# A change to a kernel

A Trainium2 kernel in Tile for eight cores. Each change is traced through the code before it is run; then its result is given, and at the end why.

## The inputs

From the reference program:

~~~python
kernel_name = 'mk_hybrid_d1_jaxref_r8_67dea5'
~~~

The reference program's inputs, by name, type and shape, before any split over the cores:

~~~text
L0_attn_a_x: bfloat16 [8, 512, 128]
L0_attn_a_Wi: bfloat16 [128, 512]
L0_attn_a_bi: bfloat16 [512]
L0_attn_a_Wx: bfloat16 [256, 384]
L0_attn_a_bx: bfloat16 [384]
L0_attn_a_Wdt: bfloat16 [64, 256]
L0_attn_a_bdt: bfloat16 [256]
L0_attn_a_A_log: bfloat16 [256, 64]
L0_attn_a_Dp: bfloat16 [256]
L0_attn_a_Wo: bfloat16 [256, 128]
L0_attn_a_bo: bfloat16 [128]
L0_attn_a_gamma: bfloat16 [128]
L0_attn_a_beta: bfloat16 [128]
L0_attn_b_Lambda_re: bfloat16 [64]
L0_attn_b_Lambda_im: bfloat16 [64]
L0_attn_b_B: bfloat16 [64, 128, 2]
L0_attn_b_C: bfloat16 [128, 64, 2]
L0_attn_b_D: bfloat16 [128]
L0_attn_b_log_step: bfloat16 [64, 1]
L0_ffn_Wg: bfloat16 [128, 8]
L0_ffn_W1: bfloat16 [8, 128, 256]
L0_ffn_W2: bfloat16 [8, 128, 256]
L0_ffn_W3: bfloat16 [8, 256, 128]
~~~

## The kernel

This version passes the check below. Parts that the changes do not touch are left out, as marked.

~~~python
import math
import concourse.bass as bass
import concourse.tile as tile
from concourse import mybir
BF = mybir.dt.bfloat16
FP16 = mybir.dt.float16
F32 = mybir.dt.float32
ALU = mybir.AluOpType
# ... lines 9 to 15 stand in the diff
def input_shard_spec():
    return {"L0_attn_a_x": (("core_a", "core_b", "hbm"), None, None)}
def kernel(tc, ins, outs):
    nc = tc.nc
    V, S, P, T, SY = nc.vector, nc.scalar, nc.gpsimd, nc.tensor, nc.sync
    g = {k[3:]: v for k, v in ins.items()}
    out = outs[0]
    from contextlib import ExitStack
    with ExitStack() as es, nc.allow_non_contiguous_dma(reason="small parameter loads"):
# ... lines 25 to 210 stand in the diff
        wg = ct([128, NE], BF, "wg")
        bsb = ct([128, 2 * D], BF, "bsb")
        csb = ct([128, 2 * NS], BF, "csb")
# ... lines 214 to 287 stand in the diff
            V.memset(COS[:, 0:1], 1.0)
            V.memset(SIN[:, 0:1], 0.0)
            cc = ct([128, 10, 2], F32, "s5_cc")
            V.tensor_copy(out=cc[:, 0, :], in_=cs[:])
            ln_ = 1
            for k in range(9):
                ck, sk = cc[:, k, 0:1], cc[:, k, 1:2]
                n_ = ln_
                t1 = wk.tile([128, 256], F32, name="s5t")
                V.tensor_scalar(out=t1[:, :n_], in0=SIN[:, :n_], scalar1=sk, scalar2=None, op0=ALU.mult)
                V.scalar_tensor_tensor(out=COS[:, n_:2 * n_], in0=COS[:, :n_], scalar=ck, in1=t1[:, :n_], op0=ALU.mult, op1=ALU.subtract)
                t2 = wk.tile([128, 256], F32, name="s5t")
                V.tensor_scalar(out=t2[:, :n_], in0=COS[:, :n_], scalar1=sk, scalar2=None, op0=ALU.mult)
                V.scalar_tensor_tensor(out=SIN[:, n_:2 * n_], in0=SIN[:, :n_], scalar=ck, in1=t2[:, :n_], op0=ALU.mult, op1=ALU.add)
                t3 = wk.tile([128, 1], F32, name="s5s")
                V.tensor_tensor(out=t3[:], in0=sk, in1=sk, op=ALU.mult)
                V.scalar_tensor_tensor(out=cc[:, k + 1, 0:1], in0=ck, scalar=ck, in1=t3[:], op0=ALU.mult, op1=ALU.subtract)
                V.scalar_tensor_tensor(out=cc[:, k + 1, 1:2], in0=ck, scalar=2.0, in1=sk, op0=ALU.mult, op1=ALU.mult)
                ln_ *= 2
            fre, fim, nr, ni, den, t_ = sm("fre"), sm("fim"), sm("nr"), sm("ni"), sm("den"), sm("t_")
            lim = sm("lim")
            V.tensor_copy(out=lim[:], in_=lp[:, 1:2])
            V.tensor_scalar(out=nr[:], in0=cs[:, 0:1], scalar1=rho[:], scalar2=-1.0, op0=ALU.mult, op1=ALU.add)
            V.tensor_tensor(out=ni[:], in0=cs[:, 1:2], in1=rho[:], op=ALU.mult)
            V.tensor_tensor(out=den[:], in0=lre[:], in1=lre[:], op=ALU.mult)
            V.scalar_tensor_tensor(out=den[:], in0=lim[:], scalar=lim[:], in1=den[:], op0=ALU.mult, op1=ALU.add)
            V.reciprocal(out=den[:], in_=den[:])
            V.tensor_tensor(out=t_[:], in0=ni[:], in1=lim[:], op=ALU.mult)
            V.scalar_tensor_tensor(out=fre[:], in0=nr[:], scalar=lre[:], in1=t_[:], op0=ALU.mult, op1=ALU.add)
            V.tensor_tensor(out=fre[:], in0=fre[:], in1=den[:], op=ALU.mult)
            V.tensor_tensor(out=t_[:], in0=nr[:], in1=lim[:], op=ALU.mult)
            V.scalar_tensor_tensor(out=fim[:], in0=ni[:], scalar=lre[:], in1=t_[:], op0=ALU.mult, op1=ALU.subtract)
            V.tensor_tensor(out=fim[:], in0=fim[:], in1=den[:], op=ALU.mult)
            co = ct([128, 4], F32, "s5_co")
            for ps_, cols in ((slice(0, 64), (fre, (fim, -1.0), fim, fre)), (slice(64, 128), (fim, fre, (fre, -1.0), fim))):
                for j, it in enumerate(cols):
                    if isinstance(it, tuple):
                        V.tensor_scalar(out=co[ps_, j:j + 1], in0=it[0][ps_, :], scalar1=it[1], scalar2=None, op0=ALU.mult)
                    else:
                        V.tensor_copy(out=co[ps_, j:j + 1], in_=it[ps_, :])
            b3 = bsb[:].rearrange("p (h r) -> p h r", r=2)
            bbT = ct([128, 2, 128], F32, "bbT")
            psbb = mm_ps([128, 2, 128])
            for j in range(2):
                t1 = wk.tile([128, D], F32, name="s5b")
                bb = wk.tile([128, D], F32, name="s5bb")
                V.tensor_scalar(out=t1[:], in0=b3[:, :, 0], scalar1=co[:, 2 * j:2 * j + 1], scalar2=None, op0=ALU.mult)
                V.scalar_tensor_tensor(out=bb[:], in0=b3[:, :, 1], scalar=co[:, 2 * j + 1:2 * j + 2], in1=t1[:], op0=ALU.mult, op1=ALU.add)
                T.transpose(psbb[:, j, :], bb[:], identf[:])
            V.tensor_copy(out=bbT[:], in_=psbb[:])
            c3 = csb[:].rearrange("h (p r) -> h p r", r=2)
            c2 = ct([128, 2, 2, NS], F32, "c2")
            V.tensor_copy(out=c2[:, 0, 0, :], in_=c3[:, :, 0])
            V.tensor_scalar(out=c2[:, 0, 1, :], in0=c3[:, :, 1], scalar1=-1.0, scalar2=None, op0=ALU.mult)
            V.tensor_copy(out=c2[:, 1, 0, :], in_=c2[:, 0, 1, :])
            V.tensor_scalar(out=c2[:, 1, 1, :], in0=c3[:, :, 0], scalar1=-1.0, scalar2=None, op0=ALU.mult)
            ccT = ct([128, 2, 128], F32, "ccT")
            pscc = mm_ps([128, 2, 128])
            for j in range(2):
                T.transpose(pscc[:, j, :], c2[:, j].rearrange("p a n -> p (a n)"), identf[:])
            V.tensor_copy(out=ccT[:], in_=pscc[:])
            dgD = ct([128, 128], F32, "dgD")
            V.tensor_scalar(out=dgD[:], in0=identf[:], scalar1=dvec[:], scalar2=None, op0=ALU.mult)
            rho_t = ct([128, CT], F32, "rho_t")
            V.memset(rho_t[:], 1.0)
            V.tensor_scalar(out=rho_t[:], in0=rho_t[:], scalar1=rho[:], scalar2=None, op0=ALU.mult)
            return COS, SIN, bbT, ccT, dgD, rho_t
        def bstats(x_in):
            st = wk.tile([128, 6], F32, name="ln_st1")
            mv = xp.tile([128, 2], F32, name="ln_mv1")
            V.bn_stats(out=st[:], in_=x_in)
            V.bn_aggr(out=mv[:], in_=st[:])
            return mv
        def rstd(mv):
            lv = wk.tile([128, 1], F32, name="ln_lv1")
            rs = xp.tile([128, 1], F32, name="ln_rs1")
            S.activation(out=lv[:], in_=mv[:, 1:2], func=ACT.Ln, bias=eps[:])
            S.activation(out=rs[:], in_=lv[:], func=ACT.Exp, scale=-0.5)
            return rs
# ... lines 367 to 373 stand in the diff
            T.matmul(pz[:], onesf[:], borf[:], start=True, stop=False)
            for h in range(2):
                T.matmul(pz[:], yT[:, h, :], wof[:, h, :], start=False, stop=(h == 1))
            z = xp.tile([128, D], F32, name="z")
            V.tensor_tensor(out=z[:], in0=pz[:], in1=xn[:, c, :], op=ALU.add)
            X[c, "z"], X[c, "zmv"] = z, bstats(z[:])
        def st_x1(c):
            z, mv = X[c, "z"], X[c, "zmv"]
            rs = rstd(mv)
            zn = wk.tile([128, D], F32, name="zn")
            V.tensor_scalar(out=zn[:], in0=z[:], scalar1=mv[:, 0:1], scalar2=rs[:], op0=ALU.subtract, op1=ALU.mult)
            V.tensor_tensor(out=zn[:], in0=zn[:], in1=gam[:], op=ALU.mult)
            x1 = xp.tile([128, D], F32, name="x1")
            V.tensor_tensor(out=x1[:], in0=zn[:], in1=xb[:, c, :], op=ALU.add)
            X[c, 1], X[c, "mv1"] = x1, bstats(x1[:])
        def st_gate(c, k):
            x_in, mv = X[c, k], X[c, f"mv{k}"]
            rs = rstd(mv)
            xf = wk.tile([128, D], F32, name="xf")
            V.tensor_scalar(out=xf[:], in0=x_in[:], scalar1=mv[:, 0:1], scalar2=rs[:], op0=ALU.subtract, op1=ALU.mult)
            pst = mm_ps([128, 128])
            T.transpose(pst[:], xf[:], identf[:])
            xh = xp.tile([128, 128], FP16, name="xh")
            xl = xp.tile([128, 128], FP16, name="xl")
            V.tensor_copy(out=xh[:], in_=pst[:])
            V.tensor_tensor(out=xl[:], in0=pst[:], in1=xh[:], op=ALU.subtract)
            psl = mm_ps([128, NE])
            T.matmul(psl[:], xh[:], wg[:], start=True, stop=False)
            T.matmul(psl[:], xl[:], wg[:], start=False, stop=True)
            lg = xp.tile([128, NE], F32, name="lg")
            V.tensor_copy(out=lg[:], in_=psl[:])
            m8 = xp.tile([128, 8], F32, name="m8")
            V.max(out=m8[:], in_=lg[:])
            nm = xp.tile([128, 1], F32, name="nm")
            V.tensor_scalar(out=nm[:], in0=m8[:, 0:1], scalar1=-1.0, scalar2=None, op0=ALU.mult)
            X[c, k, "f"] = (xh, xl, lg, m8, nm)
        def st_w(c, k):
            xh, xl, lg, m8, nm = X[c, k, "f"]
            ex = wk.tile([128, NE], F32, name="ex")
            S.activation(out=ex[:], in_=lg[:], func=ACT.Exp, bias=nm[:])
            em = wk.tile([128, NE], F32, name="em")
            V.scalar_tensor_tensor(out=em[:], in0=lg[:], scalar=m8[:, 1:2], in1=ex[:], op0=ALU.is_ge, op1=ALU.mult)
            sm_ = wk.tile([128, 1], F32, name="smx")
            V.reduce_sum(out=sm_[:], in_=em[:], axis=mybir.AxisListType.X)
            V.reciprocal(out=sm_[:], in_=sm_[:])
            wv = xp.tile([128, NE], F32, name="wv")
            V.tensor_scalar(out=wv[:], in0=em[:], scalar1=sm_[:], scalar2=None, op0=ALU.mult)
            X[c, k, "w"] = wv
        def st_hid(c, k):
# ... lines 423 to 451 left out
            if k == 1:
                x2 = xp.tile([128, D], F32, name="x2")
                V.tensor_tensor(out=x2[:], in0=pso[:], in1=X[c, 1][:], op=ALU.add)
                X[c, 2], X[c, "mv2"] = x2, bstats(x2[:])
            else:
                V.tensor_tensor(out=outc[:, c, :], in0=pso[:], in1=X[c, 3][:], op=ALU.add)
        def st_s5(c):
            COS, SIN, bbT, ccT, dgD, rho_t = X["s5"]
            x2, mv = X[c, 2], X[c, "mv2"]
            rs = rstd(mv)
            un = wk.tile([128, D], F32, name="un")
            V.tensor_scalar(out=un[:], in0=x2[:], scalar1=mv[:, 0:1], scalar2=rs[:], op0=ALU.subtract, op1=ALU.mult)
            pst = mm_ps([128, 128])
            T.transpose(pst[:], un[:], identf[:])
            unT = wk.tile([128, 128], F32, name="unT")
            V.tensor_copy(out=unT[:], in_=pst[:])
            psv = mm_ps([128, 2, CT])
            for j in range(2):
                T.matmul(psv[:, j, :], bbT[:, j, :], unT[:], start=True, stop=True)
            v1 = wk.tile([128, CT], F32, name="v1")
            v2 = wk.tile([128, CT], F32, name="v2")
            tsl = slice(c * CT, (c + 1) * CT)
            V.tensor_tensor(out=v1[:], in0=psv[:, 0, :], in1=COS[:, tsl], op=ALU.mult)
            V.tensor_tensor(out=v2[:], in0=psv[:, 1, :], in1=SIN[:, tsl], op=ALU.mult)
            V.tensor_tensor(out=v1[:], in0=v1[:], in1=v2[:], op=ALU.add)
            zz = wk.tile([128, CT], F32, name="zz")
            V.tensor_tensor_scan(out=zz[:], data0=rho_t[:], data1=v1[:],
                                 initial=(0.0 if c == 0 else X["zz"][:, CT - 1:CT]), op0=ALU.mult, op1=ALU.add)
            X["zz"] = zz
            zc = wk.tile([128, 2, CT], F32, name="zc")
            P.tensor_tensor(out=zc[:, 0, :], in0=zz[:], in1=COS[:, tsl], op=ALU.mult)
            V.tensor_tensor(out=zc[:, 1, :], in0=zz[:], in1=SIN[:, tsl], op=ALU.mult)
            psy = mm_ps([128, D])
            T.matmul(psy[:], unT[:], dgD[:], start=True, stop=False)
            for j in range(2):
                T.matmul(psy[:], zc[:, j, :], ccT[:, j, :], start=False, stop=(j == 1))
            x3 = xp.tile([128, D], F32, name="x3")
            V.tensor_tensor(out=x3[:], in0=psy[:], in1=x2[:], op=ALU.add)
            X[c, 3], X[c, "mv3"] = x3, bstats(x3[:])
        sched = {}
        def at(pos, *fns):
            sched.setdefault(pos, []).extend(fns)
        def silu_batch(items):
            def f():
                for c, k in items:
# ... lines 497 to 544 stand in the diff
            for f in sched[pos]:
                f()
        wes.close()
        fin = es.enter_context(tc.tile_pool(name="fin", bufs=1, reuse_waits="tile"))
        every = fin.tile([128, 8, NCH * D], BF, name="every")
        mine = outc[:].rearrange("p c d -> p (c d)")
        with tc.collective(replica_groups=[list(range(8))], shared_outs=[every[:]], sems=1) as ccx:
            (recv,) = ccx.sems
            ccx.remote_dma_broadcast_einops(every[:], mine, remote_sem=recv, repeat="R p f -> S p R f")
            ccx.wait_inc(recv, 16, acquire=[every[:]])
        for r in range(8):
            (SY, S)[r % 2].dma_start(out=out[r].rearrange("(c p) d -> p c d", p=128),
                                     in_=every[:, r, :].rearrange("p (c d) -> p c d", d=D))
~~~

## The check

Each version is built for the chip and then run in the instruction-level simulator with its race detector on. The run must end, and the outputs must be finite and agree with the reference within bounds. A version can fail by a data race, a semaphore race, a deadlock, NaN or inf, wrong values, a read of memory that it has not written, or a refusal by the build. The simulator fills memory that was never written with NaN and refuses most reads of bytes that still belong to an earlier tile. Tile gives a tile its slot at its first write; tiles of one tag take their slots in the order in which the code first writes them, while other ready work may be reordered; a deadlock over slots is found when the kernel is built.

## Change 1, to the kernel above

~~~diff
--- before.py
+++ after.py
@@ -9,7 +9,8 @@
 ACT = mybir.ActivationFunctionType
 L, D, DI, NS = 512, 128, 256, 64
 NCH, CT = 4, 128
-NQ = 16
+CHUNKS = ((0, 256), (256, 128), (384, 128))
+UE = 2048
 NE, HID = 8, 256
 TWO_PI = 2.0 * math.pi
 MAGIC = 12582912.0
@@ -25,186 +26,29 @@
         cst = es.enter_context(tc.tile_pool(name="cst", bufs=1))
         big = es.enter_context(tc.tile_pool(name="big", bufs=2))
         dr = es.enter_context(tc.tile_pool(name="dr", bufs=1, space=bass.MemoryType.DRAM))
-        psE = es.enter_context(tc.tile_pool(name="psE", bufs=3, space=bass.MemoryType.PSUM))
         psY = es.enter_context(tc.tile_pool(name="psY", bufs=2, space=bass.MemoryType.PSUM))
-        psM = es.enter_context(tc.tile_pool(name="psM", bufs=3, space=bass.MemoryType.PSUM))
+        psM = es.enter_context(tc.tile_pool(name="psM", bufs=6, space=bass.MemoryType.PSUM))
         def ct(shape, dt, name):
             return cst.tile(shape, dt, name=name)
         def mm_ps(shape=None, dt=F32):
             return psM.tile(shape or [128, 512], dt, name="psm")
         x_sb = ct([128, NCH, D], BF, "x_sb")
-        SY.dma_start(out=x_sb[:], in_=g["attn_a_x"][0].rearrange("(c p) d -> p c d", p=128))
-        alog2 = ct([128, 4, NS], BF, "alog2")
-        for half in range(2):
-            S.dma_start(out=alog2[64 * half:64 * half + 64], in_=g["attn_a_A_log"][:, :].rearrange("(b p) n -> p b n", p=64))
+        xr = g["attn_a_x"][0].rearrange("(c p) d -> p c d", p=128)
+        wi = ct([128, 4 * 128], BF, "wi")
+        wx = ct([128, 2, 384], BF, "wx")
+        wdt = ct([64, DI], BF, "wdt")
+        bi = ct([128, 4], BF, "bi")
+        bx = ct([128, 3], BF, "bx")
+        bxB = ct([64, 1], BF, "bxB")
+        bdt = ct([128, 2], BF, "bdt")
+        dp = ct([128, 2], BF, "dp")
         alog = ct([128, 2, NS], BF, "alog")
-        S.dma_start(out=alog[:], in_=g["attn_a_A_log"][:, :].rearrange("(h p) n -> p h n", p=128))
-        wi = ct([128, 4 * 128], BF, "wi")
-        SY.dma_start(out=wi[:], in_=g["attn_a_Wi"][:, :])
-        wx = ct([128, 2, 384], BF, "wx")
-        SY.dma_start(out=wx[:], in_=g["attn_a_Wx"][:, :].rearrange("(k p) n -> p k n", p=128))
-        wdt = ct([64, DI], BF, "wdt")
-        SY.dma_start(out=wdt[:], in_=g["attn_a_Wdt"][:, :])
-        wdt2 = ct([64, 4, 2, 64], BF, "wdt2")
-        V.tensor_copy(out=wdt2[:], in_=wdt[:].rearrange("p (b m) -> p b m", b=4).unsqueeze(2).broadcast_to([64, 4, 2, 64]))
-        def vec(name, src, k):
-            t = ct([128, k], BF, name)
-            P.dma_start(out=t[:], in_=src[:].rearrange("(k p) -> p k", p=128))
-            return t
-        bi = vec("bi", g["attn_a_bi"], 4)
-        bx = vec("bx", g["attn_a_bx"], 3)
-        bdt = vec("bdt", g["attn_a_bdt"], 2)
-        bdt2 = ct([128, 4], BF, "bdt2")
-        for half in range(2):
-            P.dma_start(out=bdt2[64 * half:64 * half + 64, :], in_=g["attn_a_bdt"][:].rearrange("(b p) -> p b", p=64))
-        dp = vec("dp", g["attn_a_Dp"], 2)
         lp = ct([128, 3], BF, "lp")
-        for half in range(2):
-            ps_ = slice(64 * half, 64 * half + 64)
-            S.dma_start(out=lp[ps_, 0:1], in_=g["attn_b_Lambda_re"][:].unsqueeze(1))
-            S.dma_start(out=lp[ps_, 1:2], in_=g["attn_b_Lambda_im"][:].unsqueeze(1))
-            S.dma_start(out=lp[ps_, 2:3], in_=g["attn_b_log_step"][:, :])
         wo = ct([128, 2, D], BF, "wo")
-        SY.dma_start(out=wo[:], in_=g["attn_a_Wo"][:, :].rearrange("(k p) n -> p k n", p=128))
         borow = ct([1, D], BF, "borow")
-        P.dma_start(out=borow[:], in_=g["attn_a_bo"][:].unsqueeze(0))
         gam = ct([128, D], BF, "gam")
-        P.dma_start(out=gam[:], in_=g["attn_a_gamma"][:].unsqueeze(0).broadcast_to([128, D]))
         bet = ct([128, D], BF, "bet")
-        P.dma_start(out=bet[:], in_=g["attn_a_beta"][:].unsqueeze(0).broadcast_to([128, D]))
         dvec = ct([128, 1], BF, "dvec")
-        P.dma_start(out=dvec[:], in_=g["attn_b_D"][:].unsqueeze(1))
-        ident = ct([128, 128], FP16, "ident")
-        identf = ct([128, 128], F32, "identf")
-        ident2 = ct([128, 64], FP16, "ident2")
-        ones_f = ct([128, 128], BF, "ones_f")
-        V.memset(ones_f[:], 1.0)
-        for t_, in_ in ((identf, ones_f[:]), (ident, ones_f[:])):
-            P.affine_select(out=t_[:], in_=in_, pattern=[[-1, 128]], base=0, channel_multiplier=1,
-                            compare_op=ALU.is_equal, fill=0.0)
-        V.tensor_tensor(out=ident2[:], in0=ident[:, 0:64], in1=ident[:, 64:128], op=ALU.add)
-        eps = ct([128, 1], F32, "eps")
-        V.memset(eps[:], 1e-5)
-        man = es.enter_context(tc.manual_schedule(engines={mybir.EngineType.Activation}))
-        def tabs(name):
-            S.preload_act_table_set(name)
-        LNEXP = "natural_log_exp_and_others"
-        tabs(LNEXP)
-        a_f = ct([128, 2, NS], F32, "a_f")
-        a_2 = ct([128, 4, NS], F32, "a_2")
-        a_hi = ct([128, 4, NS], FP16, "a_hi")
-        a_s = ct([128, 4, NS], F32, "a_s")
-        S.activation(out=a_2[:], in_=alog2[:], func=ACT.Exp)
-        S.activation(out=a_f[:], in_=alog[:], func=ACT.Exp)
-        V.tensor_scalar(out=a_2[:], in0=a_2[:], scalar1=-1.0, scalar2=-60000.0, op0=ALU.mult, op1=ALU.max)
-        V.tensor_scalar(out=a_f[:], in0=a_f[:], scalar1=-1.0, scalar2=-60000.0, op0=ALU.mult, op1=ALU.max)
-        V.tensor_copy(out=a_hi[:], in_=a_2[:])
-        V.tensor_copy(out=a_s[0:64], in_=a_hi[0:64])
-        V.tensor_tensor(out=a_s[64:128], in0=a_2[64:128], in1=a_hi[64:128], op=ALU.subtract)
-        dgA = ct([128, 4, NS, 64], FP16, "dgA")
-        def sm(name, w=1):
-            return ct([128, w], F32, "s5_" + name)
-        lre, step, th, rho = sm("lre"), sm("step"), sm("th"), sm("rho")
-        V.tensor_scalar(out=lre[:], in0=lp[:, 0:1], scalar1=-1e-4, scalar2=None, op0=ALU.min)
-        S.activation(out=step[:], in_=lp[:, 2:3], func=ACT.Exp)
-        S.activation(out=rho[:], in_=lre[:], func=ACT.Exp, scale=step[:])
-        V.tensor_tensor(out=th[:], in0=lp[:, 1:2], in1=step[:], op=ALU.mult)
-        cs = sm("cs", 2)
-        rrs = []
-        for j, off in ((0, 0.25), (1, 0.0)):
-            kk, rr = sm(f"kk{j}"), sm(f"rr{j}")
-            rrs.append(rr)
-            V.tensor_scalar(out=kk[:], in0=th[:], scalar1=1.0 / TWO_PI, scalar2=off, op0=ALU.mult, op1=ALU.add)
-            V.tensor_scalar(out=kk[:], in0=kk[:], scalar1=MAGIC, scalar2=None, op0=ALU.add)
-            V.tensor_scalar(out=kk[:], in0=kk[:], scalar1=-MAGIC, scalar2=None, op0=ALU.add)
-            V.tensor_scalar(out=rr[:], in0=th[:], scalar1=off * TWO_PI, scalar2=None, op0=ALU.add)
-            V.scalar_tensor_tensor(out=rr[:], in0=kk[:], scalar=-TWO_PI, in1=rr[:], op0=ALU.mult, op1=ALU.add)
-            V.tensor_scalar(out=rr[:], in0=rr[:], scalar1=3.1415925, scalar2=-3.1415925, op0=ALU.min, op1=ALU.max)
-        pro_es = ExitStack()
-        pro = pro_es.enter_context(tc.tile_pool(name="pro", bufs=1))
-        def pt(shape, dt, name):
-            return pro.tile(shape, dt, name=name)
-        xn = ct([128, NCH, D], F32, "xn")
-        xb = ct([128, NCH, D], F32, "xb")
-        st = pt([128, NCH, 6], F32, "st")
-        mv = pt([128, NCH, 2], F32, "mv")
-        lv = pt([128, NCH], F32, "lv")
-        rs = pt([128, NCH], F32, "rs")
-        for c in range(NCH):
-            V.bn_stats(out=st[:, c, :], in_=x_sb[:, c, :])
-            V.bn_aggr(out=mv[:, c, :], in_=st[:, c, :])
-        S.activation(out=lv[:], in_=mv[:, :, 1], func=ACT.Ln, bias=eps[:])
-        S.activation(out=rs[:], in_=lv[:], func=ACT.Exp, scale=-0.5)
-        xnh = pt([128, L], FP16, "xnh")
-        xnl = pt([128, L], FP16, "xnl")
-        psT = mm_ps()
-        for c in range(NCH):
-            V.tensor_scalar(out=xn[:, c, :], in0=x_sb[:, c, :], scalar1=mv[:, c, 0:1], scalar2=rs[:, c:c + 1],
-                            op0=ALU.subtract, op1=ALU.mult)
-            T.transpose(psT[:, c * 128:(c + 1) * 128], xn[:, c, :], identf[:])
-        S.activation(out=xnh[:], in_=psT[:], func=ACT.Copy)
-        V.tensor_tensor(out=xnl[:], in0=psT[:], in1=xnh[:], op=ALU.subtract)
-        xs = pt([128, 2, L], F32, "xs")
-        xsh = pt([128, 2, L], FP16, "xsh")
-        xsl = pt([128, 2, L], FP16, "xsl")
-        sres = pt([128, 2, L], F32, "sres")
-        for blk in range(4):
-            ps = mm_ps()
-            T.matmul(ps[:], wi[:, blk * 128:(blk + 1) * 128], xnh[:], start=True, stop=False)
-            T.matmul(ps[:], wi[:, blk * 128:(blk + 1) * 128], xnl[:], start=False, stop=True)
-            if blk < 2:
-                S.activation(out=xs[:, blk, :], in_=ps[:], func=ACT.Silu, bias=bi[:, blk:blk + 1])
-                V.tensor_copy(out=xsh[:, blk, :], in_=xs[:, blk, :])
-                V.tensor_tensor(out=xsl[:, blk, :], in0=xs[:, blk, :], in1=xsh[:, blk, :], op=ALU.subtract)
-            else:
-                S.activation(out=sres[:, blk - 2, :], in_=ps[:], func=ACT.Silu, bias=bi[:, blk:blk + 1])
-        for j in range(2):
-            S.activation(out=cs[:, j:j + 1], in_=rrs[j][:], func=ACT.Sin)
-        tabs("softplus")
-        def xdbl(lo, hi):
-            ps = mm_ps()
-            i = 0
-            for t_ in (xsh, xsl):
-                for k in range(2):
-                    T.matmul(ps[:hi - lo], wx[:, k, lo:hi], t_[:, k, :], start=(i == 0), stop=(i == 3))
-                    i += 1
-            return ps
-        ps = xdbl(0, 128)
-        dB = pt([64, L], FP16, "dB")
-        V.tensor_scalar(out=dB[:], in0=ps[0:64, :], scalar1=bx[0:64, 0:1], scalar2=None, op0=ALU.add)
-        Bf = pt([128, L], F32, "Bf")
-        S.activation(out=Bf[64:128], in_=ps[64:128, :], func=ACT.Identity, bias=bx[64:128, 0:1])
-        bdram = dr.tile([NS, NCH, CT], F32, name="bdram")
-        SY.dma_start(out=bdram[:], in_=Bf[64:128].rearrange("p (c t) -> p c t", c=NCH))
-        delta = pt([128, 2, L], F32, "delta")
-        dd = ct([128, 4, L], FP16, "dd")
-        for b in range(4):
-            ps = mm_ps()
-            T.matmul(ps[:], wdt2[:, b].rearrange("p r m -> p (r m)"), dB[:], start=True, stop=True)
-            S.activation(out=dd[:, b, :], in_=ps[:], func=ACT.Softplus, bias=bdt2[:, b:b + 1])
-        for h in range(2):
-            ps = mm_ps()
-            T.matmul(ps[:], wdt[:, h * 128:(h + 1) * 128], dB[:], start=True, stop=True)
-            S.activation(out=delta[:, h, :], in_=ps[:], func=ACT.Softplus, bias=bdt[:, h:h + 1])
-        tabs(LNEXP)
-        u = ct([128, 2, L], F32, "u")
-        V.tensor_tensor(out=u[:], in0=delta[:], in1=xs[:], op=ALU.mult)
-        a0 = ct([128, NCH - 1, 2, NS], F32, "a0")
-        cf = pt([128, 2, L], F32, "cf")
-        g1 = ct([128, 2, L], F32, "g1")
-        g2 = ct([128, 2, L], F32, "g2")
-        def late_prologue():
-            for h in range(2):
-                ps = xdbl(128 + 128 * h, 256 + 128 * h)
-                S.activation(out=cf[:, h, :], in_=ps[:], func=ACT.Identity, bias=bx[:, 1 + h:2 + h])
-            for c in range(1, NCH):
-                for h in range(2):
-                    S.activation(out=a0[:, c - 1, h, :], in_=a_f[:, h, :], func=ACT.Exp, scale=delta[:, h, c * CT:c * CT + 1])
-            V.tensor_tensor(out=g1[:], in0=cf[:], in1=sres[:], op=ALU.mult)
-            for h in range(2):
-                V.scalar_tensor_tensor(out=g2[:, h, :], in0=xs[:, h, :], scalar=dp[:, h:h + 1], in1=sres[:, h, :],
-                                       op0=ALU.mult, op1=ALU.mult)
-            V.tensor_tensor(out=xb[:], in0=x_sb[:], in1=bet[:].unsqueeze(1).broadcast_to([128, NCH, D]), op=ALU.add)
         w1 = ct([128, NE, HID], BF, "w1")
         w2 = ct([128, NE, HID], BF, "w2")
         w3 = ct([128, NE, 2, D], BF, "w3")
@@ -214,74 +58,248 @@
         wof = ct([128, 2, D], F32, "wof")
         borf = ct([1, D], F32, "borf")
         onesf = ct([1, 128], F32, "onesf")
+        def colvec(eng, t, src):
+            eng.dma_start(out=t[:], in_=src[:].rearrange("(k p) -> p k", p=128))
+        SY.dma_start(out=x_sb[:, 0:2, :], in_=xr[:, 0:2, :])
+        S.dma_start(out=wi[:], in_=g["attn_a_Wi"][:, :])
+        S.dma_start(out=wx[:], in_=g["attn_a_Wx"][:, :].rearrange("(k p) n -> p k n", p=128))
+        colvec(SY, bi, g["attn_a_bi"])
+        SY.dma_start(out=wdt[:], in_=g["attn_a_Wdt"][:, :])
+        colvec(SY, bx, g["attn_a_bx"])
+        colvec(SY, bdt, g["attn_a_bdt"])
+        SY.dma_start(out=bxB[:], in_=g["attn_a_bx"][64:128].unsqueeze(1))
+        SY.dma_start(out=x_sb[:, 2:4, :], in_=xr[:, 2:4, :])
+        ident = ct([128, 128], FP16, "ident")
+        identf = ct([128, 128], F32, "identf")
+        ones_f = ct([128, 128], BF, "ones_f")
+        V.memset(ones_f[:], 1.0)
+        P.affine_select(out=identf[:], in_=ones_f[:], pattern=[[-1, 128]], base=0, channel_multiplier=1,
+                        compare_op=ALU.is_equal, fill=0.0)
+        P.dma_start(out=alog[:], in_=g["attn_a_A_log"][:, :].rearrange("(h p) n -> p h n", p=128))
+        colvec(P, dp, g["attn_a_Dp"])
+        V.tensor_copy(out=ident[:], in_=identf[:])
+        eps = ct([128, 1], F32, "eps")
+        V.memset(eps[:], 1e-5)
+        man = es.enter_context(tc.manual_schedule(engines={mybir.EngineType.Activation}))
+        def tabs(name):
+            S.preload_act_table_set(name)
+        LNEXP = "natural_log_exp_and_others"
+        tabs(LNEXP)
+        def sm(name, w=1):
+            return ct([128, w], F32, "s5_" + name)
+        a_f = ct([128, 2, NS], F32, "a_f")
+        lre, step, th, rho = sm("lre"), sm("step"), sm("th"), sm("rho")
+        cs = sm("cs", 2)
+        rrs = [sm("rr0"), sm("rr1")]
+        def a_prep():
+            S.activation(out=a_f[:], in_=alog[:], func=ACT.Exp)
+            V.tensor_scalar(out=a_f[:], in0=a_f[:], scalar1=-1.0, scalar2=-60000.0, op0=ALU.mult, op1=ALU.max)
+        pro_es = ExitStack()
+        pro = pro_es.enter_context(tc.tile_pool(name="pro", bufs=1))
+        def pt(shape, dt, name):
+            return pro.tile(shape, dt, name=name)
+        xn = ct([128, NCH, D], F32, "xn")
+        xb = ct([128, NCH, D], F32, "xb")
+        delta = ct([128, 2, L], F32, "delta")
+        u = ct([128, 2, L], F32, "u")
+        a0 = ct([128, 2, 2, NS], F32, "a0")
+        g1 = ct([128, 2, L], F32, "g1")
+        g2 = ct([128, 2, L], F32, "g2")
+        st = pt([128, NCH, 6], F32, "st")
+        mv = pt([128, NCH, 2], F32, "mv")
+        lv = pt([128, NCH], F32, "lv")
+        rs = pt([128, NCH], F32, "rs")
+        xnh = pt([128, L], FP16, "xnh")
+        xnl = pt([128, L], FP16, "xnl")
+        xs = pt([128, 2, L], F32, "xs")
+        xsh = pt([128, 2, L], FP16, "xsh")
+        xsl = pt([128, 2, L], FP16, "xsl")
+        sres = pt([128, 2, L], F32, "sres")
+        cf = pt([128, 2, L], F32, "cf")
+        dB = pt([64, L], FP16, "dB")
+        Bf = pt([64, L], F32, "Bf")
+        bdram = dr.tile([NS, L], F32, name="bdram")
+        def p_norm(c0, n):
+            for c in range(c0, c0 + n):
+                V.bn_stats(out=st[:, c, :], in_=x_sb[:, c, :])
+                V.bn_aggr(out=mv[:, c, :], in_=st[:, c, :])
+            sl = slice(c0, c0 + n)
+            S.activation(out=lv[:, sl], in_=mv[:, sl, 1], func=ACT.Ln, bias=eps[:])
+            S.activation(out=rs[:, sl], in_=lv[:, sl], func=ACT.Exp, scale=-0.5)
+            psT = mm_ps([128, 128 * n])
+            for c in range(c0, c0 + n):
+                V.tensor_scalar(out=xn[:, c, :], in0=x_sb[:, c, :], scalar1=mv[:, c, 0:1], scalar2=rs[:, c:c + 1],
+                                op0=ALU.subtract, op1=ALU.mult)
+                T.transpose(psT[:, (c - c0) * 128:(c - c0 + 1) * 128], xn[:, c, :], identf[:])
+            ts = slice(c0 * 128, (c0 + n) * 128)
+            S.activation(out=xnh[:, ts], in_=psT[:], func=ACT.Copy)
+            V.tensor_tensor(out=xnl[:, ts], in0=psT[:], in1=xnh[:, ts], op=ALU.subtract)
+        def p_inproj(blk, t0, n):
+            ps = mm_ps([128, n])
+            T.matmul(ps[:], wi[:, blk * 128:(blk + 1) * 128], xnh[:, t0:t0 + n], start=True, stop=False)
+            T.matmul(ps[:], wi[:, blk * 128:(blk + 1) * 128], xnl[:, t0:t0 + n], start=False, stop=True)
+            return ps
+        def p_xs(t0, n):
+            ts = slice(t0, t0 + n)
+            pss = [p_inproj(blk, t0, n) for blk in range(2)]
+            for blk in range(2):
+                S.activation(out=xs[:, blk, ts], in_=pss[blk][:], func=ACT.Silu, bias=bi[:, blk:blk + 1])
+            for blk in range(2):
+                V.tensor_copy(out=xsh[:, blk, ts], in_=xs[:, blk, ts])
+                V.tensor_tensor(out=xsl[:, blk, ts], in0=xs[:, blk, ts], in1=xsh[:, blk, ts], op=ALU.subtract)
+        def p_sres():
+            for blk in range(2):
+                ps = p_inproj(2 + blk, 0, L)
+                S.activation(out=sres[:, blk, :], in_=ps[:], func=ACT.Silu, bias=bi[:, 2 + blk:3 + blk])
+        def xdbl(lo, hi, t0, n):
+            ps = mm_ps([128, n])
+            i = 0
+            for t_ in (xsh, xsl):
+                for k in range(2):
+                    T.matmul(ps[:hi - lo], wx[:, k, lo:hi], t_[:, k, t0:t0 + n], start=(i == 0), stop=(i == 3))
+                    i += 1
+            return ps
+        def p_delta(t0, n):
+            ts = slice(t0, t0 + n)
+            psd = xdbl(0, 64, t0, n)
+            psb = xdbl(64, 128, t0, n)
+            V.tensor_scalar(out=dB[:, ts], in0=psd[0:64, :], scalar1=bx[0:64, 0:1], scalar2=None, op0=ALU.add)
+            S.activation(out=Bf[:, ts], in_=psb[0:64, :], func=ACT.Identity, bias=bxB[:])
+            for h in range(2):
+                ps = mm_ps([128, n])
+                T.matmul(ps[:], wdt[:, h * 128:(h + 1) * 128], dB[:, ts], start=True, stop=True)
+                S.activation(out=delta[:, h, ts], in_=ps[:], func=ACT.Softplus, bias=bdt[:, h:h + 1])
+                V.tensor_tensor(out=u[:, h, ts], in0=delta[:, h, ts], in1=xs[:, h, ts], op=ALU.mult)
+            SY.dma_start(out=bdram[:, ts], in_=Bf[:, ts])
+        def late_prologue():
+            for h in range(2):
+                ps = xdbl(128 + 128 * h, 256 + 128 * h, 0, L)
+                S.activation(out=cf[:, h, :], in_=ps[:], func=ACT.Identity, bias=bx[:, 1 + h:2 + h])
+            for i in range(2):
+                t = CHUNKS[i + 1][0]
+                for h in range(2):
+                    S.activation(out=a0[:, i, h, :], in_=a_f[:, h, :], func=ACT.Exp, scale=delta[:, h, t:t + 1])
+            V.tensor_tensor(out=g1[:], in0=cf[:], in1=sres[:], op=ALU.mult)
+            for h in range(2):
+                V.scalar_tensor_tensor(out=g2[:, h, :], in0=xs[:, h, :], scalar=dp[:, h:h + 1], in1=sres[:, h, :],
+                                       op0=ALU.mult, op1=ALU.mult)
+            V.tensor_tensor(out=xb[:], in0=x_sb[:], in1=bet[:].unsqueeze(1).broadcast_to([128, NCH, D]), op=ALU.add)
         def late_loads():
+            P.dma_start(out=borow[:], in_=g["attn_a_bo"][:].unsqueeze(0))
+            P.dma_start(out=gam[:], in_=g["attn_a_gamma"][:].unsqueeze(0).broadcast_to([128, D]))
+            P.dma_start(out=bet[:], in_=g["attn_a_beta"][:].unsqueeze(0).broadcast_to([128, D]))
+            P.dma_start(out=dvec[:], in_=g["attn_b_D"][:].unsqueeze(1))
+            P.dma_start(out=wo[:], in_=g["attn_a_Wo"][:, :].rearrange("(k p) n -> p k n", p=128))
+            for half in range(2):
+                ps_ = slice(64 * half, 64 * half + 64)
+                SY.dma_start(out=lp[ps_, 0:1], in_=g["attn_b_Lambda_re"][:].unsqueeze(1))
+                SY.dma_start(out=lp[ps_, 1:2], in_=g["attn_b_Lambda_im"][:].unsqueeze(1))
+                SY.dma_start(out=lp[ps_, 2:3], in_=g["attn_b_log_step"][:, :])
+                SY.dma_start(out=bsb[ps_, :], in_=g["attn_b_B"][:, :, :].rearrange("p h r -> p (h r)"))
+            SY.dma_start(out=csb[:], in_=g["attn_b_C"][:, :, :].rearrange("h p r -> h (p r)"))
             SY.dma_start(out=wg[:], in_=g["ffn_Wg"][:, :])
-            for half in range(2):
-                SY.dma_start(out=bsb[64 * half:64 * half + 64, :], in_=g["attn_b_B"][:, :, :].rearrange("p h r -> p (h r)"))
-            SY.dma_start(out=csb[:], in_=g["attn_b_C"][:, :, :].rearrange("h p r -> h (p r)"))
             SY.dma_start(out=w1[:], in_=g["ffn_W1"][:, :, :].rearrange("e c h -> c e h"))
             SY.dma_start(out=w2[:], in_=g["ffn_W2"][:, :, :].rearrange("e c h -> c e h"))
             SY.dma_start(out=w3[:], in_=g["ffn_W3"][:, :, :].rearrange("e (b p) c -> p e b c", p=128))
+        def late_small():
             P.tensor_copy(out=wof[:], in_=wo[:])
             P.tensor_copy(out=borf[:], in_=borow[:])
             P.memset(onesf[:], 1.0)
-        NQU = NCH * 8
+            V.tensor_scalar(out=lre[:], in0=lp[:, 0:1], scalar1=-1e-4, scalar2=None, op0=ALU.min)
+            S.activation(out=step[:], in_=lp[:, 2:3], func=ACT.Exp)
+            S.activation(out=rho[:], in_=lre[:], func=ACT.Exp, scale=step[:])
+            V.tensor_tensor(out=th[:], in0=lp[:, 1:2], in1=step[:], op=ALU.mult)
+            for j, off in ((0, 0.25), (1, 0.0)):
+                kk, rr = sm(f"kk{j}"), rrs[j]
+                V.tensor_scalar(out=kk[:], in0=th[:], scalar1=1.0 / TWO_PI, scalar2=off, op0=ALU.mult, op1=ALU.add)
+                V.tensor_scalar(out=kk[:], in0=kk[:], scalar1=MAGIC, scalar2=None, op0=ALU.add)
+                V.tensor_scalar(out=kk[:], in0=kk[:], scalar1=-MAGIC, scalar2=None, op0=ALU.add)
+                V.tensor_scalar(out=rr[:], in0=th[:], scalar1=off * TWO_PI, scalar2=None, op0=ALU.add)
+                V.scalar_tensor_tensor(out=rr[:], in0=kk[:], scalar=-TWO_PI, in1=rr[:], op0=ALU.mult, op1=ALU.add)
+                V.tensor_scalar(out=rr[:], in0=rr[:], scalar1=3.1415925, scalar2=-3.1415925, op0=ALU.min, op1=ALU.max)
+        def second_half():
+            p_norm(2, 2)
+            tabs("silu_and_others")
+            p_xs(256, 256)
+            p_sres()
+            for j in range(2):
+                S.activation(out=cs[:, j:j + 1], in_=rrs[j][:], func=ACT.Sin)
+            tabs("softplus")
+            p_delta(256, 256)
+            tabs(LNEXP)
         outc = ct([128, NCH, D], BF, "outc")
         cy = ct([128, 2, NS], F32, "cy")
-        AAs = [ct([128, NQ, CT], F32, f"AA{i}") for i in range(3)]
+        AAs = [ct([128, UE], F32, f"AA{i}") for i in range(3)]
         for a_ in AAs:
-            P.memset(a_[:, :, 0:1], 0.0)
+            P.memset(a_[:].rearrange("p (n t) -> p n t", t=256)[:, :, 0:1], 0.0)
         live, ubs, bosd, yTd, ypd, X = {}, {}, {}, {}, {}, {}
-        def dec(qi):
-            return qi // 8, qi % 2, (qi % 8) // 2
-        def dgA_build(b, q, eng):
-            if eng is V:
-                for n in range(q * NQ, (q + 1) * NQ):
-                    V.tensor_scalar(out=dgA[:, b, n, :], in0=ident2[:], scalar1=a_s[:, b, n:n + 1], scalar2=None, op0=ALU.mult)
+        units = []
+        for ci, (t0, n_) in enumerate(CHUNKS):
+            nq = UE // n_
+            for q in range(NS // nq):
+                for h in range(2):
+                    units.append((ci, t0, n_, nq, q * nq, h))
+        NU = len(units)
+        first_of = {}
+        for i, x_ in enumerate(units):
+            first_of.setdefault(x_[0], i)
+        def v3(t, n_):
+            return t[:].rearrange("p (n t) -> p n t", t=n_)
+        def bos_load(qi):
+            ci, t0, n_, nq, n0, h = units[qi]
+            t = big.tile([128, UE], F32, name="bos")
+            SY.dma_start(out=v3(t, n_), in_=bdram[n0:n0 + nq, t0:t0 + n_].unsqueeze(0).broadcast_to([128, nq, n_]))
+            bosd[ci, n0] = t
+        def exps(qi):
+            ci, t0, n_, nq, n0, h = units[qi]
+            AA = AAs[qi % 3]
+            if ci == 1 and qi - first_of[1] < 3:
+                P.memset(v3(AA, n_)[:, :, 0:1], 0.0)
+            for j in range(nq):
+                S.activation(out=v3(AA, n_)[:, j, 1:n_], in_=delta[:, h, t0 + 1:t0 + n_], func=ACT.Exp, scale=a_f[:, h, n0 + j:n0 + j + 1])
+            live[qi] = AA
+        bps = []
+        def bcast_first():
+            for j in range(4):
+                ps = mm_ps([128, 2, 256])
+                for m in range(2):
+                    n = 2 * j + m
+                    T.matmul(ps[:, m, :], identf[0:64, n:n + 1].broadcast_to([64, 128]), Bf[:, 0:256], start=True, stop=True)
+                bps.append(ps)
+        def ubm(qi):
+            ci, t0, n_, nq, n0, h = units[qi]
+            ub = big.tile([128, UE], F32, name="ub")
+            uu = u[:, h, t0:t0 + n_].unsqueeze(1)
+            if qi < 2:
+                for j in range(4):
+                    V.tensor_tensor(out=v3(ub, n_)[:, 2 * j:2 * j + 2, :], in0=bps[j][:], in1=uu.broadcast_to([128, 2, n_]), op=ALU.mult)
             else:
-                P.tensor_tensor(out=dgA[:, b, q * NQ:(q + 1) * NQ, :], in0=ident2[:].unsqueeze(1).broadcast_to([128, NQ, 64]),
-                                in1=a_s[:, b, q * NQ:(q + 1) * NQ].unsqueeze(2).broadcast_to([128, NQ, 64]), op=ALU.mult)
-        def bos_load(c, q):
-            t = big.tile([128, NQ, CT], F32, name="bos")
-            SY.dma_start(out=t[:], in_=bdram[q * NQ:(q + 1) * NQ, c, :].unsqueeze(0).broadcast_to([128, NQ, CT]))
-            bosd[c, q] = t
-        def exps(qi):
-            c, h, q = dec(qi)
-            AA = AAs[qi % 3]
-            tsl = slice(c * CT, (c + 1) * CT)
-            for j in range(4):
-                pe = psE.tile([128, 4, CT], F32, name="pe")
-                for m in range(4):
-                    n = q * NQ + 4 * j + m
-                    for s_ in range(2):
-                        T.matmul(pe[64 * s_:64 * s_ + 64, m, :], dgA[:, 2 * h + s_, n, :], dd[:, 2 * h + s_, tsl], start=True, stop=True)
-                S.activation(out=AA[:, 4 * j:4 * j + 4, 1:CT], in_=pe[:, :, 1:CT], func=ACT.Exp)
-            live[qi] = AA
-        def ubm(qi):
-            c, h, q = dec(qi)
-            n0 = q * NQ
-            ub = big.tile([128, NQ, CT], F32, name="ub")
-            eng = V if qi == 0 else P
-            eng.tensor_tensor(out=ub[:], in0=bosd[c, q][:],
-                              in1=u[:, h, c * CT:(c + 1) * CT].unsqueeze(1).broadcast_to([128, NQ, CT]), op=ALU.mult)
-            if c > 0:
-                P.tensor_tensor(out=ub[:, :, 0], in0=ub[:, :, 0], in1=cy[:, h, n0:n0 + NQ], op=ALU.add)
+                P.tensor_tensor(out=v3(ub, n_), in0=v3(bosd[ci, n0], n_), in1=uu.broadcast_to([128, nq, n_]), op=ALU.mult)
+            if ci > 0:
+                P.tensor_tensor(out=cy[:, h, n0:n0 + nq], in0=cy[:, h, n0:n0 + nq], in1=a0[:, ci - 1, h, n0:n0 + nq], op=ALU.mult)
+                P.tensor_tensor(out=v3(ub, n_)[:, :, 0], in0=v3(ub, n_)[:, :, 0], in1=cy[:, h, n0:n0 + nq], op=ALU.add)
             ubs[qi] = ub
         def core(qi):
-            c, h, q = dec(qi)
-            n0 = q * NQ
+            ci, t0, n_, nq, n0, h = units[qi]
             AA = live.pop(qi)
             ub = ubs.pop(qi)
-            if qi % 8 == 0:
-                ypd[c] = psY.tile([128, 2, CT], F32, name="yp")
-            ypt = ypd[c]
-            hh = big.tile([128, NQ, CT], F32, name="hh")
-            V.tensor_tensor_scan(out=hh[:].rearrange("p n k -> p (n k)"), data0=AA[:].rearrange("p n k -> p (n k)"),
-                                 data1=ub[:].rearrange("p n k -> p (n k)"), initial=0.0, op0=ALU.mult, op1=ALU.add)
-            if c < NCH - 1:
-                P.tensor_tensor(out=cy[:, h, n0:n0 + NQ], in0=hh[:, :, CT - 1], in1=a0[:, c, h, n0:n0 + NQ], op=ALU.mult)
-            for n in range(NQ):
-                T.matmul(ypt[:, h, :], identf[:], hh[:, n, :], start=(qi % 8 == 0 and n == 0), stop=(qi % 8 == 7 and n == NQ - 1))
+            first = first_of[ci] == qi
+            last = qi + 1 == NU or units[qi + 1][0] != ci
+            if first:
+                yp = psY.tile([128, 2, 256], F32, name="yp")
+                for k in range(n_ // 128):
+                    ypd[t0 // 128 + k] = (yp, 128 * k)
+            ypt = ypd[t0 // 128][0]
+            hh = big.tile([128, UE], F32, name="hh")
+            parts = 2 if qi == 0 else 1
+            w = UE // parts
+            for i in range(parts):
+                sl = slice(i * w, (i + 1) * w)
+                V.tensor_tensor_scan(out=hh[:, sl], data0=AA[:, sl], data1=ub[:, sl], initial=0.0, op0=ALU.mult, op1=ALU.add)
+            if ci < 2:
+                P.tensor_copy(out=cy[:, h, n0:n0 + nq], in_=v3(hh, n_)[:, :, n_ - 1])
+            for n in range(nq):
+                T.matmul(ypt[:, h, 0:n_], identf[:], v3(hh, n_)[:, n, :], start=(first and n == 0), stop=(last and n == nq - 1))
         def s5_consts():
             COS = ct([128, L], F32, "COS")
             SIN = ct([128, L], F32, "SIN")
@@ -367,7 +385,7 @@
         def st_z(c):
             tsl = slice(c * CT, (c + 1) * CT)
             y1 = wk.tile([128, 2, CT], F32, name="y1")
-            V.tensor_tensor(out=y1[:], in0=ypd[c][:], in1=g1[:, :, tsl], op=ALU.mult)
+            V.tensor_tensor(out=y1[:], in0=ypd[c][0][:, :, ypd[c][1]:ypd[c][1] + 128], in1=g1[:, :, tsl], op=ALU.mult)
             yT = wk.tile([128, 2, CT], F32, name="yT")
             V.tensor_tensor(out=yT[:], in0=y1[:], in1=g2[:, :, tsl], op=ALU.add)
             pz = mm_ps([128, D])
@@ -497,48 +515,56 @@
                     st_hid(c, k)
                 tabs(LNEXP)
             return f
-        for c in range(NCH):
-            b = 8 * (c + 1)
-            at(b + 0, lambda c=c: st_z(c))
-            at(b + 1, lambda c=c: st_x1(c))
-            at(b + 2, lambda c=c: st_gate(c, 1))
-            at(b + 3, lambda c=c: st_w(c, 1))
-            at(b + 4, silu_batch([(c, 1)] + ([(c - 1, 3)] if c > 0 else [])))
-            at(b + 6, lambda c=c: st_s5(c))
-            at(b + 7, lambda c=c: st_gate(c, 3))
-            at(b + 8, lambda c=c: st_w(c, 3))
-        at(8 * NCH + 11, lambda: st_hid(NCH - 1, 3))
+        for c, p in ((0, 16), (1, 16), (2, 24), (3, 32)):
+            at(p, lambda c=c: st_z(c))
+            at(p + 1, lambda c=c: st_x1(c))
+            at(p + 2, lambda c=c: st_gate(c, 1))
+            at(p + 2, lambda c=c: st_w(c, 1))
+        at(19, silu_batch([(0, 1), (1, 1)]))
+        at(21, lambda: st_s5(0), lambda: st_s5(1))
+        at(22, lambda: st_gate(0, 3), lambda: st_gate(1, 3))
+        at(23, lambda: st_w(0, 3), lambda: st_w(1, 3))
+        at(27, silu_batch([(0, 3), (1, 3), (2, 1)]))
+        at(29, lambda: st_s5(2))
+        at(30, lambda: st_gate(2, 3))
+        at(31, lambda: st_w(2, 3))
+        at(35, silu_batch([(3, 1), (2, 3)]))
+        at(36, lambda: st_s5(3), lambda: st_gate(3, 3), lambda: st_w(3, 3), lambda: st_hid(3, 3))
         LA = 2
-        for q in range(2):
-            bos_load(0, q)
-        dgA_build(0, 0, V)
-        dgA_build(1, 0, V)
-        dgA_build(2, 0, P)
-        dgA_build(3, 0, P)
+        p_norm(0, 2)
+        a_prep()
+        tabs("silu_and_others")
+        p_xs(0, 256)
+        tabs("softplus")
+        p_delta(0, 256)
+        tabs(LNEXP)
+        bcast_first()
+        exps(0)
         ubm(0)
-        exps(0)
+        late_loads()
         exps(1)
-        late_loads()
-        late_prologue()
-        pro_es.close()
-        wes = ExitStack()
-        wk = wes.enter_context(tc.tile_pool(name="wk", bufs=2, reuse_waits="tile"))
-        xp = wes.enter_context(tc.tile_pool(name="xp", bufs=3, reuse_waits="tile"))
-        for qi in range(NQU):
-            c, h, q = dec(qi)
-            if qi % 2 == 0 and qi < 6:
-                for b in range(4):
-                    dgA_build(b, q + 1, V)
-            if qi + LA < NQU:
+        ubm(1)
+        bos_load(2)
+        for qi in range(NU):
+            if qi == 2:
+                late_small()
+                second_half()
+            if qi == 4:
+                late_prologue()
+            if qi == 6:
+                pro_es.close()
+                wes = ExitStack()
+                wk = wes.enter_context(tc.tile_pool(name="wk", bufs=2, reuse_waits="tile"))
+                xp = wes.enter_context(tc.tile_pool(name="xp", bufs=3, reuse_waits="tile"))
+            if qi == 8:
+                X["s5"] = s5_consts()
+            if qi + LA < NU:
                 exps(qi + LA)
-            if qi + 1 < NQU:
+            if 2 <= qi + 1 < NU:
                 ubm(qi + 1)
-            if qi % 2 == 0 and qi + 4 < NQU:
-                c2_, _, q2_ = dec(qi + 4)
-                bos_load(c2_, q2_)
+            if qi % 2 == 0 and qi + 4 < NU:
+                bos_load(qi + 4)
             core(qi)
-            if qi == 5:
-                X["s5"] = s5_consts()
             for f in sched.pop(qi, []):
                 f()
         for pos in sorted(sched):
~~~

### Trace

1. The diff in order.
 - Constants: NQ goes; CHUNKS of 256, 128 and 128 steps and UE = 2048 arrive.
 - Pools: psE goes and psM rises from 3 to 6 slots.
 - Prologue: loads are split and moved. dgA, dd, alog2, a_s, ident2, bdt2 and wdt2 go. `p_norm`, `p_xs`, `p_delta`, `second_half` and `late_small` work by time halves. bdram becomes [NS, L], Bf [64, L], a0 [128, 2, 2, NS].
 - Units: AA becomes a flat [128, 2048] viewed by `v3`; `exps` reads delta with scale a_f; `bcast_first` fills four psm tiles; `ubm`, `core`, cy and ypd are rewritten.
 - `st_z` reads a window of yp.
 - The stage schedule and the main loop are rewritten.

2. PSUM. psY holds 2 tiles of [128, 2, 256] F32, 2048 bytes each, so 2 banks; psM has 6. The total is 8, the size the Trainium skill's PSUM page gives. Can psm slots run out? `bcast_first` holds four tiles until `ubm(1)`. Between them come `exps(0)`, `ubm(0)`, `late_loads()` and `exps(1)`, none of which takes a psm tile. `p_xs` holds 2 and `p_delta` holds psd, psb and a third. In code order the live count stays under 6, so the in-order ACT stream meets no circle here.

3. Units by hand. ci 0: nq = 2048/256 = 8, eight q, two h, units 0 to 15. ci 1: nq = 16, units 16 to 23. ci 2: units 24 to 31. NU = 32, first_of = {0: 0, 1: 16, 2: 24}.

4. The decay buffers. The initial memset zeroes column 0 of every 256 block in all three AA. ACT writes `[:, j, 1:n_]`. At ci 1 the grid becomes 128; are the new column zeros cleared in each buffer? `if ci == 1 and qi - first_of[1] < 3` fires for 16, 17, 18, which use AA1, AA2, AA0. Each gets 16 zeros, and units up to 31 never write column 0 again. Reuse: `exps(qi + 2)` takes the buffer of `core(qi - 1)`, already issued. For unit 0 the scan is split at 1024, a block edge where AA is 0 and initial is 0.0. Closed.

5. The B rows. For units 0 and 1 the matmul uses `identf[0:64, n:n+1].broadcast_to([64, 128])` against `Bf[:, 0:256]`: K = 64, both from partition 0, N = 256, and every output row is Bf[n]. Both operands are F32 SBUF. Two start=True matmuls share a bank; the second clears bits, not data, per the PSUM page, and nothing accumulates there. n runs 0 to 7, exactly nq. V reads one PSUM input and one SBUF input, as allowed. The zero-step stationary operand is new; the skill shows no rule against it, and its column step 0 lies inside the quoted fast-load range anyway.

6. Other units use bos. Calls: `bos_load(2)`, then 4 at qi 0, 6 at qi 2, up to 30 at qi 26. Keys: unit 2 gives (0, 8), and unit 3 shares it; unit 16 gives (1, 0). Is a slot retaken too early? Load 6 takes load 2's slot at qi 2, after `ubm(3)` in that same trip. bdram's second half is written in `second_half()` at qi 2; the first reader of it is load 16 at qi 12. Who orders the write and read on SY? The tile accesses to bdram, a pool tile, give that dependency.

7. Carry. `core` copies the last column to cy for ci < 2; `ubm` multiplies cy by a0[ci − 1] and adds it to column 0. a0[0] uses t = 256 and a0[1] uses t = 384, the chunk starts. Unit 16 is prepared at qi 15, before `core(15)`. Does it need that? It reads h 0, n 0 to 15, written by cores 0 and 2. Unit 31 at qi 30 needs core 23. Core 16 overwrites cy only after `ubm(16)`. a0 is written at qi 4. Values agree with the recurrence.

8. yp accumulation. start is true only for the first matmul of a chunk; it clears the whole bank, so h = 1 columns overwrite first. Chunk 0 uses all 512 columns; chunks 1 and 2 use 0:128 and 256:384. The map gives ypd[0] = (yp, 0), ypd[1] = (yp, 128), ypd[2] and ypd[3] offset 0. yp2 is taken at core 24, its slot last read by `st_z(0)` and `st_z(1)` at 16. `st_z` reads only written columns.

9. First writers of moved names. bxB holds bx 64 to 127, matching the old Bf bias. bet, gam, wo, borow, dvec, lp, bsb, csb come in `late_loads`, before `late_small` (qi 2), `late_prologue` (4) and `s5_consts` (8). rr, rho and cs come at qi 2. xsh for all 512 steps is complete at qi 2, before the late `xdbl` calls. x_sb 2:4 is loaded before `p_norm(2, 2)`. ident is copied from identf. No printed remaining line uses a removed name; the body of `st_hid` is left out.

10. pro closes at qi 6, after the last printed reads of xs, sres and cf at qi 4. delta moved to cst because `exps` reads it longer. cst loses dgA (32 KiB) and dd (4 KiB) and gains delta (4 KiB), so space shrinks.

11. xp has 3 slots per tag, and chunks now run in pairs. Do tags overflow? xh, xl and wv: gate(0,3) and gate(1,3) at 22 live until 27, and gate(2,1) at 26 makes three. Exactly 3, then `st_hid` frees them in order. x3: two until 27. x1: two. ln_mv1: zmv0, zmv1, mv1_0, then mv1_1 takes zmv0's slot after its reader; later at most two carry over. zz in wk: s5(c) reads the previous one, with 2 slots. No circle.

12. ACT tables. `tabs("silu_and_others")` precedes Silu; Sin follows without a new set, as in the old order. The skill names set loads as placed before an activation that needs one. After each phase `tabs(LNEXP)` returns before `exps`. Schedule positions 32 to 36 run after the loop; every earlier one is popped inside it.

13. Weighing. No printed step leaves a missing writer, a live-slot overflow or a wrong index. The riskiest new access is the carry across unequal chunks with the changed AA grid; the three ci 1 memsets and a0 at 256 and 384 close it. The zero-step stationary operand and the set name remain small doubts at the build. The forecast is that the version passes.

Verdict before the run: it passes the check (chance of passing: 82 in 100).

### Result

The version passed the check.

## Why change 1 passed

A near version read memory that it had not written, or went out of bounds:

~~~text
concourse.bass_interp.WorkerFailure: Worker process crashed during simulation: 1 (exit code 1), 2 (exit code 1), 3 (exit code 1), 4 (exit code 1), 5 (exit code 1), 6 (exit code 1), 7 (exit code 1), 8 (exit code 1)
Worker 1 raised RuntimeError: Attempt to read data for sbuf tensor a0_170 (id: 47) accessed memory that's uninitialized
(The other workers' errors are in this exception's `raised`, and on stderr.)
~~~

From that version to this one:

~~~diff
--- before.py
+++ after.py
@@ -277,4 +277,5 @@
                 P.tensor_tensor(out=v3(ub, n_), in0=v3(bosd[ci, n0], n_), in1=uu.broadcast_to([128, nq, n_]), op=ALU.mult)
             if ci > 0:
+                P.tensor_tensor(out=cy[:, h, n0:n0 + nq], in0=cy[:, h, n0:n0 + nq], in1=a0[:, ci - 1, h, n0:n0 + nq], op=ALU.mult)
                 P.tensor_tensor(out=v3(ub, n_)[:, :, 0], in0=v3(ub, n_)[:, :, 0], in1=cy[:, h, n0:n0 + nq], op=ALU.add)
             ubs[qi] = ub
@@ -297,5 +298,5 @@
                 V.tensor_tensor_scan(out=hh[:, sl], data0=AA[:, sl], data1=ub[:, sl], initial=0.0, op0=ALU.mult, op1=ALU.add)
             if ci < 2:
-                P.tensor_tensor(out=cy[:, h, n0:n0 + nq], in0=v3(hh, n_)[:, :, n_ - 1], in1=a0[:, ci, h, n0:n0 + nq], op=ALU.mult)
+                P.tensor_copy(out=cy[:, h, n0:n0 + nq], in_=v3(hh, n_)[:, :, n_ - 1])
             for n in range(nq):
                 T.matmul(ypt[:, h, 0:n_], identf[:], v3(hh, n_)[:, n, :], start=(first and n == 0), stop=(last and n == nq - 1))
~~~

The near version broke at the carry. `core` runs from qi 0, but `late_prologue()` now writes `a0` only at `if qi == 4`.

The near version multiplied inside `core`, under `if ci < 2`, by `a0[:, ci, h, n0:n0 + nq]`. Cores 0 to 3 are issued before any write to `a0`, and Tile takes dependencies from the order of the code, so no wait could supply those bytes. The message names `a0_170` and uninitialized memory. It names no instruction; the first reader is likely the multiply in `core(0)`.

This version leaves `P.tensor_copy(out=cy[:, h, n0:n0 + nq], in_=v3(hh, n_)[:, :, n_ - 1])` in `core` and multiplies in `ubm` under `if ci > 0`, by `a0[:, ci - 1, ...]`. The first such unit is 16, prepared at qi 15, long after qi 4. The index is the same one: the factor at the next chunk's start, 256 or 384. `core(16)` overwrites `cy` after `ubm(16)` has used it.

The starting kernel also multiplied in `core`; there `late_prologue()` stood before the whole loop. The deciding rule, that a read needs an earlier write, comes from the check and the message.

The trace in hindsight. The forecast was right. Step 7 decided it: `core` only copies, `ubm` multiplies, unit 16 is prepared at qi 15 and `a0` is written at qi 4. It stated those times without spelling out that cores 0 to 3 run before the write. No step that the forecast rests on is found false. Step 1 wrongly counts `late_small` among the parts that work by time halves: it takes no time slice and prepares small parameters. Step 5's remark on the fast-load range does not bear on this operand, since the Trainium skill's TensorE page gives fast weight load only to weights that are not FP32. Steps 9 and 11 rest partly on the omitted body of `st_hid`. The pass settles for the build and simulator the doubts over the zero-step stationary operand and the set name in `tabs("silu_and_others")`; a chip is not run.

To carry over. When a one-time preparation such as `late_prologue()` moves from before a loop into a trip of it, list every use of each tensor it writes in the earlier trips; a factor needed only by a later chunk can be read there instead of when the earlier chunk ends.
